# A change to a kernel

A Trainium2 kernel in Tile. Each change is traced through the code before it is run; then its result is given, and at the end why.

## The reference

~~~python
import numpy as np
import jax
import jax.numpy as jnp
def _softmax(x, axis=-1):
    return jax.nn.softmax(x, axis=axis)
def _gelu(x):
    return jax.nn.gelu(x, approximate=True)
def _silu(x):
    return jax.nn.silu(x)
def _sigmoid(x):
    return jax.nn.sigmoid(x)
def _layernorm(x, axis=-1, eps=1e-05):
    m = jnp.mean(x, axis=axis, keepdims=True)
    v = jnp.var(x, axis=axis, keepdims=True)
    return (x - m) / jnp.sqrt(v + eps)
def _scatter_add(tgt, idx, src, axis=0):
    return tgt.at[idx].add(src)
def _segment_sum(src, seg, n):
    return jax.ops.segment_sum(src, seg, n)
kernel_name = 'mk_sandwich_d1_jaxref_r8_c21502'
def setup_inputs(seed: int=0):
    np.random.seed(seed)
    _w = jnp.asarray
    def _L0_attn_setup():
        import jax, jax.numpy as jnp
        import numpy as np
        Q_DIM = 512
        N_HEADS = 32
        HEAD_DIM = 128
        INNER = N_HEADS * HEAD_DIM
        EPS = 1e-06
        def rms_norm(x, w):
            xf = x.astype(jnp.float32)
            var = jnp.mean(xf * xf, axis=-1, keepdims=True)
            return (w.astype(jnp.float32) * xf * jax.lax.rsqrt(var + EPS)).astype(x.dtype)
        key = jax.random.key(seed)
        ks = jax.random.split(key, 12)
        s = 1.0 / np.sqrt(Q_DIM)
        return {'hidden_states': jax.random.normal(ks[0], (2, 256, Q_DIM), dtype=jnp.float32), 'Wq': jax.random.normal(ks[1], (Q_DIM, INNER), dtype=jnp.float32) * s, 'bq': jnp.zeros((INNER,), dtype=jnp.float32), 'Wk': jax.random.normal(ks[2], (Q_DIM, INNER), dtype=jnp.float32) * s, 'bk': jnp.zeros((INNER,), dtype=jnp.float32), 'Wv': jax.random.normal(ks[3], (Q_DIM, INNER), dtype=jnp.float32) * s, 'bv': jnp.zeros((INNER,), dtype=jnp.float32), 'Wo': jax.random.normal(ks[4], (INNER, Q_DIM), dtype=jnp.float32) * s, 'bo': jnp.zeros((Q_DIM,), dtype=jnp.float32), 'gq': jnp.ones((INNER,), dtype=jnp.float32), 'gk': jnp.ones((INNER,), dtype=jnp.float32)}
    _L0_attn_in = _L0_attn_setup()
    def _L0_ffn_setup():
        import jax, jax.numpy as jnp
        import numpy as np
        MAX_THRESHOLD = 1.0 / 8.0
        SCALING = 32.0 / 16.0
        key = jax.random.key(seed)
        ks = jax.random.split(key, 8)
        B_, S, D, O, E, R = (4, 256, 512, 512, 8, 16)
        sd = 1.0 / np.sqrt(D)
        return {'x': jax.random.normal(ks[0], (B_, S, D), jnp.float32), 'W_base': jax.random.normal(ks[1], (O, D), jnp.float32) * sd, 'b_base': jax.random.normal(ks[2], (O,), jnp.float32) * 0.01, 'W_gate': jax.random.normal(ks[3], (E, D), jnp.float32) * sd, 'W_thr': jax.random.normal(ks[4], (1, D), jnp.float32) * sd, 'b_thr': jax.random.normal(ks[5], (1,), jnp.float32) * 0.01, 'A': jax.random.normal(ks[6], (E, R, D), jnp.float32) * sd, 'B': jax.random.normal(ks[7], (O,), jnp.float32)[None, :, None] * jnp.zeros((E, O, R), jnp.float32) + jax.random.normal(jax.random.fold_in(key, 7), (E, O, R), jnp.float32) * (1.0 / np.sqrt(R))}
    _L0_ffn_in = _L0_ffn_setup()
    _d = {'L0_attn_hidden_states': _L0_attn_in['hidden_states'], 'L0_attn_Wq': _L0_attn_in['Wq'], 'L0_attn_bq': _L0_attn_in['bq'], 'L0_attn_Wk': _L0_attn_in['Wk'], 'L0_attn_bk': _L0_attn_in['bk'], 'L0_attn_Wv': _L0_attn_in['Wv'], 'L0_attn_bv': _L0_attn_in['bv'], 'L0_attn_Wo': _L0_attn_in['Wo'], 'L0_attn_bo': _L0_attn_in['bo'], 'L0_attn_gq': _L0_attn_in['gq'], 'L0_attn_gk': _L0_attn_in['gk'], 'L0_ffn_W_base': _L0_ffn_in['W_base'], 'L0_ffn_b_base': _L0_ffn_in['b_base'], 'L0_ffn_W_gate': _L0_ffn_in['W_gate'], 'L0_ffn_W_thr': _L0_ffn_in['W_thr'], 'L0_ffn_b_thr': _L0_ffn_in['b_thr'], 'L0_ffn_A': _L0_ffn_in['A'], 'L0_ffn_B': _L0_ffn_in['B']}
    _x0 = _d['L0_attn_hidden_states']
    _d['L0_attn_hidden_states'] = jax.random.normal(jax.random.fold_in(jax.random.key(seed), 1), (2, 512, 512), dtype=_x0.dtype)
    del _x0
    return _d
def reference(L0_attn_hidden_states, L0_attn_Wq, L0_attn_bq, L0_attn_Wk, L0_attn_bk, L0_attn_Wv, L0_attn_bv, L0_attn_Wo, L0_attn_bo, L0_attn_gq, L0_attn_gk, L0_ffn_W_base, L0_ffn_b_base, L0_ffn_W_gate, L0_ffn_W_thr, L0_ffn_b_thr, L0_ffn_A, L0_ffn_B):
    def _L0_attn_ref(hidden_states, Wq, bq, Wk, bk, Wv, bv, Wo, bo, gq, gk):
        import jax, jax.numpy as jnp
        import numpy as np
        Q_DIM = 512
        N_HEADS = 32
        HEAD_DIM = 128
        INNER = N_HEADS * HEAD_DIM
        EPS = 1e-06
        def rms_norm(x, w):
            xf = x.astype(jnp.float32)
            var = jnp.mean(xf * xf, axis=-1, keepdims=True)
            return (w.astype(jnp.float32) * xf * jax.lax.rsqrt(var + EPS)).astype(x.dtype)
        B, S, _ = hidden_states.shape
        q = hidden_states @ Wq + bq
        k = hidden_states @ Wk + bk
        v = hidden_states @ Wv + bv
        q = rms_norm(q, gq)
        k = rms_norm(k, gk)
        q = q.reshape(B, S, N_HEADS, HEAD_DIM).transpose(0, 2, 1, 3)
        k = k.reshape(B, S, N_HEADS, HEAD_DIM).transpose(0, 2, 1, 3)
        v = v.reshape(B, S, N_HEADS, HEAD_DIM).transpose(0, 2, 1, 3)
        scale = 1.0 / np.sqrt(HEAD_DIM)
        attn = jnp.einsum('bhqd,bhkd->bhqk', q.astype(jnp.float32), k.astype(jnp.float32)) * scale
        attn = jax.nn.softmax(attn, axis=-1)
        out = jnp.einsum('bhqk,bhkd->bhqd', attn, v.astype(jnp.float32))
        out = out.transpose(0, 2, 1, 3).reshape(B, S, INNER).astype(hidden_states.dtype)
        return out @ Wo + bo
    def _L0_ffn_ref(x, W_base, b_base, W_gate, W_thr, b_thr, A, B):
        import jax, jax.numpy as jnp
        import numpy as np
        MAX_THRESHOLD = 1.0 / 8.0
        SCALING = 32.0 / 16.0
        base = jnp.einsum('bsd,od->bso', x, W_base) + b_base
        D = x.shape[-1]
        xf = x.reshape(-1, D)
        gate_logits = jax.nn.softmax(xf @ W_gate.T, axis=-1)
        thresholds = jax.nn.sigmoid(xf @ W_thr.T + b_thr) * MAX_THRESHOLD
        adapted = gate_logits - thresholds
        selected = (adapted >= 0).astype(x.dtype)
        weights = adapted * selected
        wsum = jnp.sum(weights, axis=-1, keepdims=True)
        wsum = jnp.where(wsum == 0, jnp.ones_like(wsum), wsum)
        weights = weights / wsum
        h = jnp.einsum('nd,erd->ner', xf, A)
        moe = jnp.einsum('ner,ne,eor->no', h, weights, B) * SCALING
        out = base + moe.reshape(base.shape)
        return out
    x = L0_attn_hidden_states
    x = x + _layernorm(_L0_attn_ref(_layernorm(x, axis=-1), L0_attn_Wq, L0_attn_bq, L0_attn_Wk, L0_attn_bk, L0_attn_Wv, L0_attn_bv, L0_attn_Wo, L0_attn_bo, L0_attn_gq, L0_attn_gk), axis=-1)
    x = x + _layernorm(_L0_ffn_ref(_layernorm(x, axis=-1), L0_ffn_W_base, L0_ffn_b_base, L0_ffn_W_gate, L0_ffn_W_thr, L0_ffn_b_thr, L0_ffn_A, L0_ffn_B), axis=-1)
    return x
_drawn_inputs = setup_inputs
def setup_inputs(seed=0):
    import zlib
    import numpy as np
    out = dict(_drawn_inputs(seed))
    spreads = {'L0_attn_bq': (0.0, 0.1),
     'L0_attn_bk': (0.0, 0.8),
     'L0_attn_bv': (0.0, 0.1),
     'L0_attn_bo': (0.0, 0.1),
     'L0_attn_gq': (1.0, 0.2),
     'L0_attn_gk': (1.0, 0.2)}
    factors = {'L0_ffn_b_base': 8.0}
    for name, (base, spread) in spreads.items():
        noise = np.random.default_rng([zlib.crc32(name.encode()), seed]).standard_normal(out[name].shape)
        drawn = base * np.exp(spread * noise) if base else spread * noise
        out[name] = jnp.asarray(drawn.astype(out[name].dtype))
    for name, factor in factors.items():
        out[name] = (out[name] * factor).astype(out[name].dtype)
    return out
~~~

## The kernel

This version passes the check below. Parts that the changes do not touch are left out, as marked.

~~~python
from contextlib import ExitStack
import concourse.bass as bass
import concourse.tile as tile
from concourse import mybir
from concourse.bass import ts
from concourse.bass_isa import ReduceOp
from concourse.masks import make_identity
from concourse._compat import with_exitstack
F32 = mybir.dt.float32
AF = mybir.ActivationFunctionType
ALU = mybir.AluOpType
AX = mybir.AxisListType
P = 128
S = 512
D = 512
H = 32
INNER = H * P
NT = S // P
NK = D // P
GH = 4
E, R = 8, 16
ET = mybir.EngineType
IN_ORDER = {ET.PE, ET.DVE, ET.Activation, ET.Pool}
LN_EPS = 1e-5
RMS_EPS = 1e-6
@with_exitstack
def kernel_body(ctx: ExitStack, tc: tile.TileContext, x, wq, wk, wv, wo, vecs, rows, wbase, gates, bexp, out):
    nc = tc.nc
    B = x.shape[0]
    N = H * B
# ... lines 31 to 43 stand in the diff
    def tt(name):
        return tmp.tile([P, 512], F32, tag="tmp", name=name)
    def wide(name):
        return spool.tile([P, NT, 512], F32, tag="wide", name=name)
    turn_of = [0]
    def pt(name, tag=None):
        if tag is None:
            tag = ("ps", "aux")[turn_of[0] % 2]
            turn_of[0] += 1
        return psum.tile([P, 512], F32, tag=tag, name=name)
    def load_x(b, t, name):
        xt = xpool.tile([P, D], F32, tag="x", name=f"{name}{b}_{t}")
        nc.sync.dma_start(out=xt, in_=x[b, ts(t, P), :])
        return xt
    def load_w(src, name):
        w = wpool.tile([P, 4, 512], F32, tag="w", name=name)
        nc.sync.dma_start(out=w, in_=src.rearrange("(c p) f -> p c f", p=P))
        return w
    xs = [[load_x(b, t, "x") for t in range(NT)] for b in range(B)]
    wq0 = load_w(wq[:, ts(0, GH * P)], "w_q0")
    ident = const.tile([P, P], F32, tag="ident", name="ident")
    make_identity(nc, ident)
    ones = const.tile([P, P], F32, tag="ones", name="ones")
    nc.gpsimd.memset(ones, 1.0)
    epst = const.tile([P, 3], F32, tag="epst", name="epst")
    nc.gpsimd.memset(epst[:, 0:1], LN_EPS)
    nc.gpsimd.memset(epst[:, 1:2], RMS_EPS)
    nc.gpsimd.memset(epst[:, 2:3], P * RMS_EPS)
    vec = const.tile([P, 5, H], F32, tag="vec", name="vec")
    nc.sync.dma_start(out=vec, in_=vecs)
    bq, bk, bv = (vec[:, i, :] for i in range(3))
    row = const.tile([P, 2 * D + 1], F32, tag="row", name="row")
    nc.sync.dma_start(out=row, in_=rows.partition_broadcast(P))
    bo_b, bbase_b, bthr = row[:, 0:D], row[:, D : 2 * D], row[:, 2 * D : 2 * D + 1]
    nbthr = const.tile([P, 1], F32, tag="nbthr", name="nbthr")
    def norms(srcs, name):
        waiting = []
        def ready():
            i, mv, rs = waiting.pop(0)
            nc.vector.reciprocal(rs, rs)
            shift = small.tile([P, 1], F32, tag="shift", name=f"shift_{name}_{i}")
            nc.vector.scalar_tensor_tensor(shift, mv[:, 0:1], -1.0, rs, ALU.mult, ALU.mult)
            return i, rs, shift
        for i, src in enumerate(srcs):
            st = small.tile([P, 6], F32, tag="st", name=f"st_{name}_{i}")
            mv = small.tile([P, 2], F32, tag="mv", name=f"mv_{name}_{i}")
            nc.vector.bn_stats(st, src)
            nc.vector.bn_aggr(mv, st)
            rs = small.tile([P, 1], F32, tag="rs", name=f"rs_{name}_{i}")
            nc.scalar.activation(rs, mv[:, 1:2], AF.Sqrt, bias=epst[:, 0:1], scale=1.0)
            waiting.append((i, mv, rs))
            if i > 0:
                yield ready()
        yield ready()
    def norm_transposed(tiles, name, tag):
        n = wide(f"n_{name}")
        pss = [pt(f"nt_{name}_{c}", tag) for c in range(NK)]
        for i, rs, shift in norms(tiles, name):
            nc.scalar.activation(n[:, i, :], tiles[i], AF.Identity, bias=shift, scale=rs)
            for c in range(NK):
                nc.tensor.transpose(pss[c][:, ts(i, P)], n[:, i, ts(c, P)], ident)
        outs = []
        for c in range(NK):
            o = npool.tile([P, 512], F32, tag="nT", name=f"nT_{name}_{c}")
            if c % 2 == 0:
                nc.vector.tensor_copy(o, pss[c])
            else:
                nc.scalar.copy(o, pss[c])
            outs.append(o)
        return outs
    def token_sums(xTs):
        (b11, b21), (b12, b22) = ((xT[0:2], xT[2:4]) for xT in xTs)
        t1, t2, t3, t4 = (
            [xpool.tile([P, 512], F32, tag="x", name=f"t{i + 1}_{c}") for c in range(2)] for i in range(4)
        )
        for c in range(2):
            nc.vector.tensor_tensor(t1[c], b12[c], b11[c], ALU.subtract)
            nc.vector.tensor_tensor(t2[c], b22[c], t1[c], ALU.subtract)
            nc.vector.tensor_tensor(t3[c], b22[c], b12[c], ALU.subtract)
            nc.vector.tensor_tensor(t4[c], b21[c], t2[c], ALU.subtract)
        return [t1, t2, t3, t4]
    def weight_sums(w, name):
        a11, a12, a21, a22 = w[:, 0:2, 0:256], w[:, 2:4, 0:256], w[:, 0:2, 256:512], w[:, 2:4, 256:512]
        out = [vpool.tile([P, 2, 256], F32, tag="v", name=f"s{i + 1}_{name}") for i in range(4)]
        s1, s2, s3, s4 = out
        nc.gpsimd.tensor_tensor(s1, a21, a22, ALU.add)
        nc.gpsimd.tensor_tensor(s2, s1, a11, ALU.subtract)
# ... lines 131 to 137 stand in the diff
        for g in range(G):
            a11, a12, a22, s1, s2, s3, s4 = parts
            if g + 1 < G:
                w = load_w(w_src[:, ts(g + 1, GH * P)], f"w_{name}{g + 1}")
                parts = weight_sums(w, f"{name}{g + 1}")
            def product(i, a, x, j):
                ps = pt(f"p{i}_{name}{g}_{j}")
                for c in range(2):
                    nc.tensor.matmul(ps, a[:, c, ts(j, P)], x[c], start=(c == 0), stop=(c == 1))
                return ps
            def column(v, j):
                return v[:, g * GH + j : g * GH + j + 1]
            def tile_of(what, j):
                return opool.tile([P, 512], F32, tag="o", name=f"{what}_{name}{g}_{j}")
            def head(b, j):
                return pool.tile([P, 512], F32, tag=name, name=f"{name}{b}_{g * GH + j}")
            def keep_it(o, b, j):
                h = g * GH + j
                if b not in begun:
                    begun.add(b)
                    nc.scalar.activation(accs[b], o, AF.Square)
                else:
# ... lines 160 to 167 stand in the diff
            for j in two:
                ps = product(1, a11, xTs[0][0:2], j)
                nc.scalar.activation(u1[j], ps, AF.Identity, bias=column(bias, j), scale=1.0)
            for j in two:
                ps = product(2, a12, xTs[0][2:4], j)
                o = head(0, j)
                nc.vector.tensor_tensor(o, ps, u1[j], ALU.add)
                keep_it(o, 0, j)
            if len(xTs) < B:
# ... lines 177 to 201 stand in the diff
                nc.vector.tensor_tensor(o, ps, u2[j], ALU.add)
                keep_it(o, 1, j)
            yield g
    def attention():
        xTs = [norm_transposed(xs[0], "a0", "aux")]
        nc.vector.tensor_scalar(nbthr, bthr, -1.0, None, ALU.mult)
        gqk = const.tile([P, H], F32, tag="gqk", name="gqk")
        nc.vector.tensor_tensor(gqk, vec[:, 3, :], vec[:, 4, :], ALU.mult)
        same = const.tile([P, 4, 32], F32, tag="same", name="same")
        for i in range(4):
# ... lines 212 to 238 stand in the diff
                nc.tensor.matmul(ssk[:, t : t + 1], acck[b][:, ts(t, P)], ones[:, 0:1], start=True, stop=True)
            nc.scalar.activation(rks[b], ssk[:, 0:NT], AF.Sqrt, bias=epst[:, 2:3], scale=float(P) / INNER)
            nc.vector.reciprocal(rks[b], rks[b])
        vs, wos = {}, {}
# ... lines 243 to 310 stand in the diff
                nc.sync.dma_start(out=v, in_=keptv[b, g, t])
                vs[b, g, t] = v
        qs, kk = {}, {}
        def fetch(i):
            h, b = divmod(i, B)
# ... lines 316 to 326 stand in the diff
            s = wide(f"s{b}_{h}")
            for k in range(NT):
# ... lines 329 to 347 stand in the diff
            nc.vector.transpose(dT, d)
            part = small.tile([P, 16], F32, tag="part", name=f"part{i}")
            nc.vector.tensor_reduce(part, dT.rearrange("p (j r) -> p j r", r=32), AX.X, ALU.add)
            return part
        def reciprocals(i, part):
            psd = pt(f"psd{i}", "ps")
            nc.tensor.matmul(psd[:, 0:16], same.rearrange("p i c -> p (i c)"), part, start=True, stop=True)
            inv = small.tile([P, 16], F32, tag="inv", name=f"inv{i}")
            nc.vector.reciprocal(inv, psd[:, 0:16])
            r = tt(f"r{i}")
            nc.vector.transpose(
                r.rearrange("p (j c) -> p j c", c=32), inv.unsqueeze(2).to_broadcast([P, 16, 32])
            )
            return r
        def below_top(i):
            s, top = ss[i], ms[i]
            nc.vector.tensor_tensor(s, s, top.unsqueeze(1).to_broadcast([P, NT, 512]), ALU.subtract)
        def exponentials(i):
            nc.scalar.activation(ss[i], ss[i], AF.Exp)
        os = {}
        def weighted(i):
            h, b = divmod(i, B)
            g, j = divmod(h, GH)
            po = pt(f"o{b}_{h}", "aux")
            for k in range(NT):
                nc.tensor.matmul(po, vs[b, g, k][:, ts(j, P)], ss[i][:, k, :], start=(k == 0), stop=(k == NT - 1))
            return po
        def divided(i, po, r):
            h, b = divmod(i, B)
            o = opool.tile([P, 512], F32, tag="o", name=f"oh{b}_{h}")
# ... lines 378 to 384 stand in the diff
            for j in range(GH):
# ... lines 386 to 409 stand in the diff
                fetch(i + 3)
            if n == 2:
# ... lines 412 to 441 stand in the diff
        for add in adds:
            add()
        adds = [outward(NG - 1, NT + n, "aux") for n in range(NT)]
        for b in range(B):
            x2 = ys[b * NT : (b + 1) * NT]
            for _ in residual(again[b], x2, f"r{b}"):
                pass
            if b == 0:
                first = ffn(0, x2, wb, gate_sb, bexp_sb)
                next(first)
                for add in adds:
                    add()
                next(first)
            else:
                second = ffn(1, x2, wb, gate_sb, bexp_sb)
                for part in (second, first, first, second, second):
                    next(part)
                for _ in first:
                    pass
                for _ in second:
                    pass
    def residual(xts, ys, name):
        waiting = []
        def add():
            i, rs = waiting.pop(0)
            nc.vector.scalar_tensor_tensor(ys[i], ys[i], rs, xts[i], ALU.mult, ALU.add)
            return i
        for i, rs, shift in norms(ys, name):
            nc.scalar.activation(xts[i], xts[i], AF.Identity, bias=shift, scale=1.0)
            if waiting:
                yield add()
            waiting.append((i, rs))
        yield add()
    def ffn(b, xs, w, gate_sb, bexp_sb):
        xT = norm_transposed(xs, f"f{b}", "ps" if b == 0 else "aux")
        yield
        hs = wide(f"hs{b}")[:, :, 0 : E * R + E + 1]
        for t in range(NT):
            ps = pt(f"hg{b}_{t}", "aux")
            for c in range(NK):
                nc.tensor.matmul(
                    ps[:, 0 : E * R + E + 1], xT[c][:, ts(t, P)], gate_sb[:, c, :], start=(c == 0), stop=(c == NK - 1)
                )
            nc.scalar.copy(hs[:, t, :], ps[:, 0 : E * R + E + 1])
        pss = []
        for t in range(NT):
            ps = pt(f"f{b}_{t}", "ps")
            for c in range(NK):
                nc.tensor.matmul(ps, xT[c][:, ts(t, P)], w[:, c, :], start=(c == 0), stop=False)
            pss.append(ps)
        yield
        def sm(name, n=NT):
            return small.tile([P, n], F32, tag=name, name=f"{name}{b}", bufs=1)
        def per_token(v):
            return v.unsqueeze(2).to_broadcast([P, NT, E])
        gl = hs[:, :, E * R : E * R + E]
        mx = sm("gmx")
        nc.vector.tensor_reduce(mx, gl, AX.X, ALU.max)
        ew = small.tile([P, NT, E], F32, tag="ew", name=f"ew{b}", bufs=1)
        nc.vector.tensor_tensor(ew, gl, per_token(mx), ALU.subtract)
        nc.scalar.activation(ew, ew, AF.Exp)
        thr = sm("thr")
        nc.scalar.activation(thr, hs[:, :, E * R + E], AF.Exp, bias=nbthr, scale=-1.0)
        nc.vector.tensor_scalar(thr, thr, 8.0, 8.0, ALU.mult, ALU.add)
        nc.vector.reciprocal(thr, thr)
        se = sm("gse")
        nc.vector.tensor_reduce(se, ew, AX.X, ALU.add)
        nc.vector.reciprocal(se, se)
        nc.vector.tensor_tensor(ew, ew, per_token(se), ALU.mult)
        nc.vector.tensor_tensor(ew, ew, per_token(thr), ALU.subtract)
        nc.vector.tensor_scalar(ew, ew, 0.0, None, ALU.max)
        ws = sm("gws")
        nc.vector.tensor_reduce(ws, ew, AX.X, ALU.add)
        iz = sm("giz")
        nc.vector.tensor_scalar(iz, ws, 0.0, None, ALU.is_equal)
        nc.vector.tensor_tensor(ws, ws, iz, ALU.add)
        nc.vector.reciprocal(ws, ws)
        nc.vector.tensor_scalar(ws, ws, 2.0, None, ALU.mult)
        nc.vector.tensor_tensor(ew, ew, per_token(ws), ALU.mult)
        pst = pt(f"hT{b}", "aux")
        for t in range(NT):
            hw = tt(f"hw{b}_{t}")
            nc.vector.tensor_tensor(
                hw[:, 0 : E * R].rearrange("p (e r) -> p e r", r=R),
                hs[:, t, 0 : E * R].rearrange("p (e r) -> p e r", r=R),
                ew[:, t, :].unsqueeze(2).to_broadcast([P, E, R]),
                ALU.mult,
            )
            nc.tensor.transpose(pst[:, ts(t, P)], hw[:, 0:P], ident)
        yield
        hT = tt(f"hwT{b}")
        nc.scalar.copy(hT, pst)
        zs = []
        for t in range(NT):
            nc.tensor.matmul(pss[t], hT[:, ts(t, P)], bexp_sb, start=False, stop=True)
            z = vpool.tile([P, 512], F32, tag="v", name=f"z{b}_{t}")
            nc.vector.tensor_tensor(z, pss[t], bbase_b, ALU.add)
            zs.append(z)
        yield
        for t in residual(xs, zs, f"z{b}"):
            nc.sync.dma_start(out=out[b, ts(t, P), :], in_=zs[t])
# ... lines 543 to 548 left out
):
# ... lines 550 to 553 left out
    arrays = {
        "x": L0_attn_hidden_states,
        "wq": L0_attn_Wq,
        "wk": L0_attn_Wk,
        "wv": L0_attn_Wv,
        "wo": L0_attn_Wo,
        "vecs": np.stack([np.asarray(v).reshape(H, P).T for v in head_vectors], axis=1),
        "rows": np.concatenate([np.asarray(v).reshape(-1) for v in (L0_attn_bo, L0_ffn_b_base, L0_ffn_b_thr)]),
        "wbase": np.asarray(L0_ffn_W_base).T,
        "gates": np.concatenate(
            [np.asarray(L0_ffn_A).reshape(E * R, D), np.asarray(L0_ffn_W_gate), np.asarray(L0_ffn_W_thr)], axis=0
        ).T,
        "bexp": np.asarray(L0_ffn_B).transpose(0, 2, 1).reshape(E * R, D),
# ... lines 567 to 570 left out
    args = [nc.dram_tensor(k, v.shape, mybir.dt.from_np(v.dtype), kind="ExternalInput").ap() for k, v in arrays.items()]
    args.append(nc.dram_tensor("out", shape, F32, kind="ExternalOutput").ap())
# ... lines 573 to 576 left out
~~~

## The check

Each version is built for the chip and then run in the instruction-level simulator with its race detector on. The run must end, and the outputs must be finite and agree with the reference within bounds. A version can fail by a data race, a semaphore race, a deadlock, NaN or inf, wrong values, a read of memory that it has not written, or a refusal by the build. The simulator fills memory that was never written with NaN and refuses most reads of bytes that still belong to an earlier tile. Tile gives a tile its slot at its first write; tiles of one tag take their slots in the order in which the code first writes them, while other ready work may be reordered; a deadlock over slots is found when the kernel is built.

## Change 1, to the kernel above

~~~diff
--- before.py
+++ after.py
@@ -31,13 +31,16 @@
     const = ctx.enter_context(tc.tile_pool(name="const", bufs=1))
     xpool = ctx.enter_context(tc.tile_pool(name="xpool", bufs=B * NT))
     npool = ctx.enter_context(tc.tile_pool(name="npool", bufs=B * NK))
-    vpool = ctx.enter_context(tc.tile_pool(name="vpool", bufs=2 * B * NT))
+    ypool = ctx.enter_context(tc.tile_pool(name="ypool", bufs=B * NT))
+    upool = ctx.enter_context(tc.tile_pool(name="upool", bufs=7))
+    vpool = ctx.enter_context(tc.tile_pool(name="vpool", bufs=3 * NT))
     qpool = ctx.enter_context(tc.tile_pool(name="qpool", bufs=5))
     kpool = ctx.enter_context(tc.tile_pool(name="kpool", bufs=5))
-    opool = ctx.enter_context(tc.tile_pool(name="opool", bufs=GH * B + 8))
+    opool = ctx.enter_context(tc.tile_pool(name="opool", bufs=GH * B + 5))
     spool = ctx.enter_context(tc.tile_pool(name="spool", bufs=3))
     tmp = ctx.enter_context(tc.tile_pool(name="tmp", bufs=6))
-    wpool = ctx.enter_context(tc.tile_pool(name="wpool", bufs=4))
+    wpool = ctx.enter_context(tc.tile_pool(name="wpool", bufs=2))
+    hpool = ctx.enter_context(tc.tile_pool(name="hpool", bufs=3))
     small = ctx.enter_context(tc.tile_pool(name="small", bufs=4))
     psum = ctx.enter_context(tc.tile_pool(name="psum", bufs=4, space=bass.MemoryType.PSUM))
     dram = ctx.enter_context(tc.tile_pool(name="dram", bufs=1, space=bass.MemoryType.DRAM))
@@ -131,7 +134,7 @@
         nc.gpsimd.tensor_tensor(s3, a11, a21, ALU.subtract)
         nc.gpsimd.tensor_tensor(s4, a12, s2, ALU.subtract)
         return [a11, a12, a22] + out
-    def project(xTs, sums, w_src, bias, step, name, pool, keep, accs, w, gain=None):
+    def project(xTs, sums, w_src, bias, step, name, pool, keep, accs, w, between=lambda: None):
         G = H // GH
         begun = set()
         parts = weight_sums(w, f"{name}0")
@@ -160,8 +163,6 @@
                     sq = tt(f"sq_{name}{b}_{h}")
                     nc.scalar.activation(sq, o, AF.Square)
                     nc.gpsimd.tensor_tensor(accs[b], accs[b], sq, ALU.add)
-                if gain is not None:
-                    nc.scalar.activation(o, o, AF.Copy, scale=gain[:, h : h + 1])
                 nc.sync.dma_start(out=keep[b, h], in_=o)
             two = range(2)
             u1 = [tile_of("u1", j) for j in two]
@@ -177,25 +178,30 @@
                 xTs.append(norm_transposed(xs[1], "a1", "aux"))
                 sums.extend(token_sums(xTs))
             t1, t2, t3, t4 = sums
+            between()
             u2 = [tile_of("u2", j) for j in two]
             for j in two:
                 ps = product(6, s2, t2, j)
                 nc.vector.tensor_tensor(u2[j], ps, u1[j], ALU.add)
+            between()
             u3 = [tile_of("u3", j) for j in two]
             for j in two:
                 ps = product(7, s3, t3, j)
                 nc.vector.scalar_tensor_tensor(u3[j], ps, column(step, j), u2[j], ALU.add, ALU.add)
+            between()
             for j in two:
                 ps = product(4, a22, t4, j)
                 o = head(0, j + 2)
                 nc.vector.tensor_tensor(o, ps, u3[j], ALU.add)
                 keep_it(o, 0, j + 2)
+            between()
             for j in two:
                 ps = product(5, s1, t1, j)
                 o = head(1, j + 2)
                 nc.vector.tensor_tensor(o, ps, u3[j], ALU.add)
                 nc.vector.tensor_tensor(u2[j], ps, u2[j], ALU.add)
                 keep_it(o, 1, j + 2)
+            between()
             for j in two:
                 ps = product(3, s4, xTs[1][2:4], j)
                 o = head(1, j)
@@ -212,27 +218,56 @@
             rows32 = slice(32 * i, 32 * i + 32)
             for j in range(4):
                 nc.vector.tensor_copy(same[rows32, j, :], ident[rows32, rows32])
-        rqs = [const.tile([P, 512], F32, tag=f"rq{b}", name=f"rq{b}") for b in range(B)]
+        rqs = [ypool.tile([P, 512], F32, tag="y", name=f"rq{b}") for b in range(B)]
         rks = [const.tile([P, NT], F32, tag=f"rk{b}", name=f"rk{b}") for b in range(B)]
         keptq = dram.tile([B, H, P, 512], F32, tag="q", name="keptq")
         keptk = dram.tile([B, H, P, 512], F32, tag="k", name="keptk")
-        accq = [const.tile([P, 512], F32, tag=f"accq{b}", name=f"accq{b}") for b in range(B)]
-        acck = [const.tile([P, 512], F32, tag=f"acck{b}", name=f"acck{b}") for b in range(B)]
+        G = GH * B
+        NG = H // GH
+        accq = [ypool.tile([P, 512], F32, tag="y", name=f"accq{b}") for b in range(B)]
+        acck = [ypool.tile([P, 512], F32, tag="y", name=f"acck{b}") for b in range(B)]
         steps = const.tile([P, 2, H], F32, tag="steps", name="steps")
         for i in range(2):
             of, to = (v.rearrange("p (g j) -> p g j", j=GH) for v in (vec[:, i, :], steps[:, i, :]))
             nc.vector.tensor_tensor(to[:, :, 0:2], of[:, :, 2:4], of[:, :, 0:2], ALU.subtract)
+        keptw = dram.tile([NG // 2, 4, 2, P, 512], F32, tag="w", name="keptw")
+        wvq = wv.rearrange("(k c p) (q f) -> k c p q f", p=P, c=2, f=512)
+        def value_sums(p, c):
+            a11, a12, a21, a22 = ws = [kpool.tile([P, 512], F32, tag="k", name=f"a{i}_v{p}_{c}") for i in range(4)]
+            for w, (q, k) in zip(ws, ((0, 0), (0, 1), (1, 0), (1, 1))):
+                nc.sync.dma_start(out=w, in_=wvq[k, c, :, 2 * p + q, :])
+            s1, s3, s4 = a22, a21, a12
+            s2 = kpool.tile([P, 512], F32, tag="k", name=f"s2_v{p}_{c}")
+            nc.gpsimd.tensor_tensor(s1, a21, a22, ALU.add)
+            nc.gpsimd.tensor_tensor(s2, s1, a11, ALU.subtract)
+            nc.gpsimd.tensor_tensor(s3, a11, a21, ALU.subtract)
+            nc.gpsimd.tensor_tensor(s4, a12, s2, ALU.subtract)
+            for i, w in enumerate((s1, s2, s3, s4)):
+                nc.sync.dma_start(out=keptw[p, i, c], in_=w)
+        keptqs = dram.tile([B, H, P, 512], F32, tag="qs", name="keptqs")
+        def scaled(i):
+            h, b = divmod(i, B)
+            q = qpool.tile([P, 512], F32, tag="q", name=f"qr{b}_{h}")
+            nc.sync.dma_start(out=q, in_=keptq[b, h])
+            nc.vector.scalar_tensor_tensor(q, q, gqk[:, h : h + 1], rqs[b], ALU.mult, ALU.mult)
+            nc.sync.dma_start(out=keptqs[b, h], in_=q)
+        pending = []
+        def scale_some():
+            for _ in range(2):
+                if pending:
+                    scaled(pending.pop(0))
         sums4 = []
-        for _ in project(xTs, sums4, wq, bq, steps[:, 0, :], "q", qpool, keptq, accq, wq0, gqk):
-            pass
+        for g in project(xTs, sums4, wq, bq, steps[:, 0, :], "q", qpool, keptq, accq, wq0):
+            value_sums(g // 2, g % 2)
         wk0 = load_w(wk[:, ts(0, GH * P)], "w_k0")
-        for g in project(xTs, sums4, wk, bk, steps[:, 1, :], "k", kpool, keptk, acck, wk0):
+        for g in project(xTs, sums4, wk, bk, steps[:, 1, :], "k", kpool, keptk, acck, wk0, between=scale_some):
             if g == 0:
                 for b in range(B):
                     ssq = pt(f"ssq{b}")
                     nc.tensor.matmul(ssq, ones, accq[b], start=True, stop=True)
                     nc.scalar.activation(rqs[b], ssq, AF.Sqrt, bias=epst[:, 1:2], scale=1.0 / INNER)
                     nc.vector.reciprocal(rqs[b], rqs[b])
+                pending.extend(range(N))
         def key_scales(b):
             ssk = pt(f"ssk{b}")
             for t in range(NT):
@@ -243,68 +278,55 @@
         def load_wo(g):
             wos[g] = load_w(wo[ts(g, GH * P), :], f"wo{g}")
         keptv = dram.tile([B, H // GH, NT, P, 512], F32, tag="v", name="keptv")
-        def value_weights(p):
-            wa, wb = (load_w(wv[:, ts(2 * p + i, GH * P)], f"wv{2 * p + i}") for i in range(2))
-            a11, a12, a21, a22 = ([w[:, i + c, :] for c in range(2)] for w in (wa, wb) for i in (0, 2))
-            s1, s2, s3, s4 = (
-                [vpool.tile([P, 512], F32, tag="v", name=f"s{i + 1}_v{p}_{c}") for c in range(2)] for i in range(4)
-            )
-            for c in range(2):
-                nc.gpsimd.tensor_tensor(s1[c], a21[c], a22[c], ALU.add)
-                nc.gpsimd.tensor_tensor(s2[c], s1[c], a11[c], ALU.subtract)
-                nc.gpsimd.tensor_tensor(s3[c], a11[c], a21[c], ALU.subtract)
-                nc.gpsimd.tensor_tensor(s4[c], a12[c], s2[c], ALU.subtract)
-            return a11, a12, a22, s1, s2, s3, s4
         def values():
             t1, t2, t3, t4 = sums4
             (b11, b21), (_, b22) = ((xT[0:2], xT[2:4]) for xT in xTs)
-            parts = value_weights(0)
-            for p in range(H // GH // 2):
-                a11, a12, a22, s1, s2, s3, s4 = parts
-                for tiles in ((0, 1), (2, 3)):
-                    def product(i, a, x, t):
-                        ps = pt(f"v{i}_{p}_{t}")
-                        for c in range(2):
-                            nc.tensor.matmul(ps, x[c][:, ts(t, P)], a[c], start=(c == 0), stop=(c == 1))
-                        return ps
-                    def tile_of(what, t):
-                        return opool.tile([P, 512], F32, tag="o", name=f"{what}_v{p}_{t}")
-                    def keep(b, half, t, ps, u):
-                        o = tile_of(f"o{b}{half}", t)
-                        nc.vector.tensor_tensor(o, ps, u, ALU.add)
-                        nc.sync.dma_start(out=keptv[b, 2 * p + half, t], in_=o)
-                    u1, u2, u3 = {}, {}, {}
-                    for t in tiles:
-                        ps = product(1, a11, b11, t)
-                        u1[t] = tile_of("u1", t)
-                        nc.scalar.copy(u1[t], ps)
-                    yield
-                    for t in tiles:
-                        keep(0, 0, t, product(2, a12, b21, t), u1[t])
-                    yield
-                    for t in tiles:
-                        ps = product(6, s2, t2, t)
-                        u2[t] = tile_of("u2", t)
-                        nc.vector.tensor_tensor(u2[t], ps, u1[t], ALU.add)
-                    yield
-                    for t in tiles:
-                        ps = product(7, s3, t3, t)
-                        u3[t] = tile_of("u3", t)
-                        nc.vector.tensor_tensor(u3[t], ps, u2[t], ALU.add)
-                    yield
-                    for t in tiles:
-                        keep(0, 1, t, product(4, a22, t4, t), u3[t])
-                    yield
-                    for t in tiles:
-                        ps = product(5, s1, t1, t)
-                        keep(1, 1, t, ps, u3[t])
-                        nc.vector.tensor_tensor(u2[t], ps, u2[t], ALU.add)
-                    if tiles[0] > 0 and p + 1 < H // GH // 2:
-                        parts = value_weights(p + 1)
-                    yield
-                    for t in tiles:
-                        keep(1, 0, t, product(3, s4, b22, t), u2[t])
-                    yield
+            def weights(p, i):
+                w = hpool.tile([P, 2, 512], F32, tag="h", name=f"w{i}_v{p}")
+                if i in (1, 2, 4):
+                    q, k = ((0, 0), (0, 1), None, (1, 1))[i - 1]
+                    nc.sync.dma_start(out=w, in_=wvq[k, :, :, 2 * p + q, :].rearrange("c p f -> p c f"))
+                else:
+                    nc.sync.dma_start(out=w, in_=keptw[p, {5: 0, 6: 1, 7: 2, 3: 3}[i]].rearrange("c p f -> p c f"))
+                return w
+            order = ((1, b11), (2, b21), (6, t2), (7, t3), (4, t4), (5, t1), (3, b22))
+            todo = [(p, tiles, i, x) for p in range(NG // 2) for tiles in ((0, 1), (2, 3)) for i, x in order]
+            ws = [weights(p, i) for p, _, i, _ in todo[0:2]]
+            u1, u2, u3 = {}, {}, {}
+            for n, (p, tiles, i, x) in enumerate(todo):
+                w = ws.pop(0)
+                if n + 2 < len(todo):
+                    ws.append(weights(todo[n + 2][0], todo[n + 2][2]))
+                for t in tiles:
+                    ps = pt(f"v{i}_{p}_{t}", "aux")
+                    for c in range(2):
+                        nc.tensor.matmul(ps, x[c][:, ts(t, P)], w[:, c, :], start=(c == 0), stop=(c == 1))
+                    def tile_of(what):
+                        return upool.tile([P, 512], F32, tag="u", name=f"{what}_v{p}_{t}")
+                    def exits(i=i, p=p, t=t, ps=ps, tile_of=tile_of):
+                        def keep(b, half, u):
+                            o = tile_of(f"o{b}{half}")
+                            nc.vector.tensor_tensor(o, ps, u, ALU.add)
+                            nc.sync.dma_start(out=keptv[b, 2 * p + half, t], in_=o)
+                        if i == 1:
+                            u1[t] = tile_of("u1")
+                            nc.scalar.copy(u1[t], ps)
+                        elif i == 2:
+                            keep(0, 0, u1[t])
+                        elif i == 6:
+                            u2[t] = u1[t]
+                            nc.vector.tensor_tensor(u2[t], ps, u1[t], ALU.add)
+                        elif i == 7:
+                            u3[t] = tile_of("u3")
+                            nc.vector.tensor_tensor(u3[t], ps, u2[t], ALU.add)
+                        elif i == 4:
+                            keep(0, 1, u3[t])
+                        elif i == 5:
+                            keep(1, 1, u3[t])
+                            nc.vector.tensor_tensor(u2[t], ps, u2[t], ALU.add)
+                        else:
+                            keep(1, 0, u2[t])
+                    yield exits
         def fetch_v(b, g):
             for t in range(NT):
                 v = vpool.tile([P, 512], F32, tag="v", name=f"v{b}_{g}_{t}")
@@ -316,11 +338,8 @@
             k = kpool.tile([P, 512], F32, tag="k", name=f"kh{b}_{h}")
             nc.sync.dma_start(out=k, in_=keptk[b, h])
             q = qpool.tile([P, 512], F32, tag="q", name=f"qh{b}_{h}")
-            nc.sync.dma_start(out=q, in_=keptq[b, h])
+            nc.sync.dma_start(out=q, in_=keptqs[b, h])
             qs[i], kk[i] = q, k
-        def scaled(i):
-            h, b = divmod(i, B)
-            nc.gpsimd.tensor_tensor(qs[i], qs[i], rqs[b], ALU.mult)
         ss, ms = {}, {}
         def scores(i):
             h, b = divmod(i, B)
@@ -329,19 +348,23 @@
                 ps = pt(f"pss{b}_{h}_{k}", "ps")
                 nc.tensor.matmul(ps, kk[i][:, ts(k, P)], qs[i], start=True, stop=True)
                 nc.scalar.activation(s[:, k, :], ps, AF.Copy, scale=rks[b][:, k : k + 1])
-            m = tt(f"m{b}_{h}")
+            ss[i] = s
+        def top_of(i):
+            if i == N:
+                return
+            s = ss[i]
+            m = tt(f"m{i}")
             nc.vector.tensor_tensor(m, s[:, 0, :], s[:, 1, :], ALU.max)
             nc.vector.tensor_tensor(m, m, s[:, 2, :], ALU.max)
             nc.vector.tensor_tensor(m, m, s[:, 3, :], ALU.max)
-            top = tt(f"top{b}_{h}")
-            nc.gpsimd.partition_all_reduce(top, m, P, ReduceOp.max)
-            ss[i], ms[i] = s, top
+            ms[i] = tt(f"top{i}")
+            nc.gpsimd.partition_all_reduce(ms[i], m, P, ReduceOp.max)
         def sums(i):
             s = ss[i]
             d = tt(f"d{i}")
-            nc.gpsimd.tensor_tensor(d, s[:, 0, :], s[:, 1, :], ALU.add)
-            nc.gpsimd.tensor_tensor(d, d, s[:, 2, :], ALU.add)
-            nc.gpsimd.tensor_tensor(d, d, s[:, 3, :], ALU.add)
+            nc.vector.tensor_tensor(d, s[:, 0, :], s[:, 1, :], ALU.add)
+            nc.vector.tensor_tensor(d, d, s[:, 2, :], ALU.add)
+            nc.vector.tensor_tensor(d, d, s[:, 3, :], ALU.add)
             return d
         def turned(i, d):
             dT = tt(f"dT{i}")
@@ -378,7 +401,7 @@
             nc.vector.tensor_tensor(o, po, r, ALU.mult)
             nc.scalar.activation(o, o, AF.Identity, bias=bv[:, h : h + 1], scale=1.0)
             os[b, h] = o
-        ys = [xpool.tile([P, 512], F32, tag="x", name=f"y{n}") for n in range(B * NT)]
+        ys = [ypool.tile([P, 512], F32, tag="y", name=f"y{n}") for n in range(B * NT)]
         def outward(g, n, tag=None):
             b, t = divmod(n, NT)
             ps = pt(f"psy{b}_{g}_{t}", tag or "aux")
@@ -386,24 +409,21 @@
                 o = os[b, g * GH + j]
                 nc.tensor.matmul(ps, o[:, ts(t, P)], wos[g][:, j, :], start=(j == 0), stop=(j == GH - 1))
             return lambda: nc.vector.tensor_tensor(ys[n], ps, bo_b if g == 0 else ys[n], ALU.add)
-        G = GH * B
-        NG = H // GH
         v_steps = values()
-        steps_of_v, kept_back = 7 * 2 * NG // 2, 14
-        for n in range(steps_of_v - kept_back):
-            next(v_steps)
-            if n in (1, 2):
-                key_scales(n - 1)
-            if n == steps_of_v - kept_back - 6:
+        for n in range(28):
+            next(v_steps)()
+            if n in (2, 4):
+                key_scales(n // 2 - 1)
+            if n == 12:
                 for i in range(3):
                     fetch(i)
-                for i in range(2):
-                    scaled(i)
-            if n == steps_of_v - kept_back - 4:
+            if n == 18:
                 scores(0)
-        for b in range(B):
-            fetch_v(b, 0)
-        po = d = None
+                top_of(0)
+                for b in range(B):
+                    fetch_v(b, 0)
+        left = 28 * (NG // 2 - 1)
+        po = None
         for i in range(N):
             g, n = divmod(i, G)
             if i + 3 < N:
@@ -412,30 +432,33 @@
                 load_wo(g)
             if n >= G - 2 and g + 1 < NG:
                 fetch_v(n - G + 2, g + 1)
-            if i + 2 < N:
-                scaled(i + 2)
+            part = turned(i - 1, sums(i - 1)) if i > 0 else None
             below_top(i)
             if i + 1 < N:
                 scores(i + 1)
             exponentials(i)
-            for _ in range(14 * (i + 1) // G - 14 * i // G if i < G else 0):
-                next(v_steps)
+            if i > 0:
+                divided(i - 1, po, reciprocals(i - 1, part))
+            exits = []
+            want = 28 * (i + 1) // G if i < G else 28 + 56 * (i + 1 - G) // (5 * G)
+            while left and 84 - left < want:
+                exits.append(next(v_steps))
+                left -= 1
             adds = [outward(g - 1, n)] if g > 0 else []
-            part = turned(i - 1, d) if i > 0 else None
-            for add in adds:
-                add()
-            last, po = po, weighted(i)
-            if i > 0:
-                divided(i - 1, last, reciprocals(i - 1, part))
-            d = sums(i)
-        divided(N - 1, po, reciprocals(N - 1, turned(N - 1, d)))
+            top_of(i + 1)
+            for work in exits + adds:
+                work()
+            po = weighted(i)
+        divided(N - 1, po, reciprocals(N - 1, turned(N - 1, sums(N - 1))))
         again = [[kpool.tile([P, 512], F32, tag="k", name=f"xr{b}_{t}") for t in range(NT)] for b in range(B)]
         for b in range(B):
             for t in range(NT):
                 nc.sync.dma_start(out=again[b][t], in_=x[b, ts(t, P), :])
         wb = load_w(wbase, "wb")
-        we = wpool.tile([P, 4 * 512], F32, tag="w", name="we")
-        bexp_sb, gate_sb = we[:, 0:D], we[:, D : D + NK * (E * R + E + 1)].rearrange("p (c f) -> p c f", c=NK)
+        bexp_sb = hpool.tile([P, 2, 512], F32, tag="h", name="bexp_sb")[:, 0, :]
+        gate_sb = hpool.tile([P, 1024], F32, tag="h", name="gate_sb")[:, 0 : NK * (E * R + E + 1)].rearrange(
+            "p (c f) -> p c f", c=NK
+        )
         nc.sync.dma_start(out=gate_sb, in_=gates.rearrange("(c p) f -> p c f", p=P))
         nc.sync.dma_start(out=bexp_sb, in_=bexp)
         adds = [outward(NG - 1, n, "ps") for n in range(NT)]
~~~

### Trace

1. The hunks in the diff's order.
- Pools: new `ypool` (8), `upool` (7) and `hpool` (3). `vpool` goes 16 to 12, `opool` 16 to 13, `wpool` 4 to 2.
- `project`: `gain` is gone, and `between()` is called five times per group.
- `attention` setup: `rqs`, `accq` and `acck` move to tag "y". `value_sums` writes DRAM `keptw`. `scaled` writes DRAM `keptqs`.
- `values()`: now yields an exit closure per (product, t). It uses tags "h" and "u" and PSUM tag "aux".
- `fetch` reads `keptqs`, `top_of` is split out of `scores`, and `sums` moves to the vector engine.
- Main loops: 28 first value steps with `fetch_v` at n == 18, then a new quota for the remaining 84.
- `ys` moves to `ypool`. `bexp_sb` and `gate_sb` move to `hpool`.

2. Space, by difference in KiB per partition. Added: `ypool` 16, `upool` 14, `hpool` 3 x 4 = 12. Removed: `vpool` 8, `opool` 6, `wpool` 16, and six 2 KiB tiles from `const` = 12. That is 42 added against 42 removed, so the total equals that of the version that builds.

3. `value_sums`: does overwriting in place lose an operand? `s1, s3, s4 = a22, a21, a12`. S1 = a21 + a22 goes into a22. S2 = s1 - a11 takes its own tile. S3 = a11 - a21 goes into a21 after its last other use. S4 = a12 - s2 goes into a12. All four sums are right. The live tiles are 4 + 1 = 5, which fits `kpool` at 5. Group yields 0..7 give (p, c) from (0,0) to (3,1), so `keptw` is filled. All operands are SBUF, legal for gpsimd.

4. `scaled`: is every `keptqs[b, h]` written before `fetch`? `pending` is filled after g = 0. Groups 1..7 give 7 x 5 x 2 = 70 pops, and 64 are needed. `rqs` is computed at g = 0 before any pop. The gain and the rms factor are both multiplied in, and squares are taken of the ungained `o` as before. Closed by 70 >= 64.

5. Tag "y": `rqs`, `accq` and `acck` are six tiles. `ys[0]` is first written in trip 8 by `outward(0, 0)`, long after the last reads of all six by `scaled` and `key_scales`. Eight slots then hold the eight `ys`.

6. Tag "h": at trip n the tiles n, n+1 and n+2 are live, three in all, and tile n-1 has had its last matmul. Tag "w": `wos[g]` loads at n == 2 while `wos[g-1]` is in use, two slots; `project` likewise holds two. Tag "u": two u1 (aliased as u2), two u3, and transient outputs, inside seven.

7. PSUM "aux" has four banks. Trip 0 takes 3 value steps, trip 1 takes 7 - 3 = 4, with no `outward` while g == 0. From i = 8 on there are one or two steps plus one `outward`. `po` of the previous trip is read by `divided` before these are written, and `weighted(i)` comes after the exits. No slot cycle is visible.

8. Tag "o": eight `os` of the previous group plus three new ones by n = 3 make 11, then four are released by `outward(g-1, 3)`. Thirteen suffices. Tag "v": at n = 6 four slots are free. At n = 7 the tiles of (0, g) were last read by `weighted(8g+6)`, which stands earlier. That closes too.

9. What does `values()` write by which step? `todo` for p = 0 has tiles (0,1) then (2,3), in product order 1, 2, 6, 7, 4, 5, 3, with one yield for each t.
- Steps 0,1: u1. Steps 2,3: `keep(0, 0)`, writing `keptv[0, 0, 0..1]`.
- Steps 4..11: products 6, 7, 4, 5. Steps 12,13: product 3, `keep(1, 0)`, writing `keptv[1, 0, 0..1]`.
- Steps 14,15: u1 for t = 2,3. Steps 16,17: `keptv[0, 0, 2..3]`.
- Steps 18..25: products 6, 7, 4, 5. Steps 26,27: `keptv[1, 0, 2..3]`.

10. When does the first fetch read? The loop runs `next(v_steps)()` for n in 0..27, and inside `if n == 18:` stand `scores(0)`, `top_of(0)` and `for b in range(B): fetch_v(b, 0)`. So after steps 0..18 the loads of `keptv[0, 0, 0..3]` and `keptv[1, 0, 0..3]` are issued. The batch-0 loads are covered by steps 2, 3, 16 and 17. For batch 1, t = 0,1 come from steps 12,13, but t = 2,3 are written only by steps 26,27, eight steps later in the code. Could the dependency tracking save it? It orders accesses as the code issues them. The read precedes the write, so the write is made to wait for the read. The DMA therefore reads 2 x 128 x 512 floats of DRAM that nothing has written. `weighted(1)` then uses `vs[1, 0, 2]` and `vs[1, 0, 3]` as stationary operands.

11. Are the later fetches sound? Groups 2 and 3 need p = 1, steps 0..27 of the 84, done by i = 7. Group 4 of batch 1 is fetched at trip 31, when the quota after trip 30 is 28 + 56*23//40 = 60 >= 56, sound. Group 6 of batch 1 is fetched at trip 47, before that trip's steps. The quota after trip 46 is 28 + 56*39//40 = 82, so steps 82,83 (`keptv[1, 6, 2..3]`) are still to come. The same fault occurs a second time.

12. Closure check: `tile_of` takes p and t late, but only for a name; the indices in `keep` are bound by defaults. The Trainium skill does not say whether repeated names matter, and nothing rests on it here.

13. Weighing. No slot cycle, space refusal or illegal operand was found, so the build should finish. The fault of step 10 is certain on every schedule, since program order itself puts the read first. It should be met as a read of never-written DRAM. If it is not caught there, the NaN fill spreads through `weighted(1)` to the output, so E is the near alternative. Forecast: failure by reading `keptv[1, 0, 2..3]` before it is written.

Verdict before the run: it reads memory that it has not written, or goes out of bounds (chance of passing: 4 in 100).

### Result

The version produced NaN or inf.

~~~text
NonfiniteError: keptv_2541 has 65536 nan elements, 100%
~~~

## Trying a fix

Steps 10 and 11. The named tensor is `keptv`, and 65536 = 128 x 512 is one `[P, 512]` block, likely `keptv[1, 0, 2]`, wholly unwritten. Each `fetch_v` for batch 1 must follow its last `keep`, both for group 0 and for group 6.

~~~diff
--- before.py
+++ after.py
@@ -421,6 +421,6 @@
                 scores(0)
                 top_of(0)
-                for b in range(B):
-                    fetch_v(b, 0)
+                fetch_v(0, 0)
+        fetch_v(1, 0)
         left = 28 * (NG // 2 - 1)
         po = None
@@ -441,5 +441,5 @@
                 divided(i - 1, po, reciprocals(i - 1, part))
             exits = []
-            want = 28 * (i + 1) // G if i < G else 28 + 56 * (i + 1 - G) // (5 * G)
+            want = 28 * (i + 1) // G if i < G else 28 + 56 * (i + 1 - G) // (5 * G - 1)
             while left and 84 - left < want:
                 exits.append(next(v_steps))
~~~

Batch 1 of group 0 is fetched after all 28 steps. The quota after trip 46 becomes 28 + 56 * 39 // 39 = 84, before the fetch at trip 47; group 4 has 61 against 56. A trip still takes at most two steps, so "aux" peaks as before, and no pool grows. Tag "v" keeps its order. The remaining risk is a wrong value that the NaN hid. Chance of passing: 88 in 100.

The patched version passed the check.

The run bears out the order fault: the NaN is gone and the outputs agree with the reference, though the patched version was not run on a chip. The patch cures it and keeps the change. In the code's order batch 1's first loads now stand behind value steps 19 to 27, while batch 0 keeps its early fetch. The two hunks ran together, so neither is proven alone. The statement that a trip takes at most two steps holds only from trip 8 on: trips 0 to 7 take three or four, with the old quota and the new one alike.

## Why change 1 failed

The deciding rule is that a load of DRAM placed before the store of the same bytes gets the old contents. It comes from the code order with Tile's dependency tracking, which makes the later store wait for the load. Before the change, `steps_of_v - kept_back` was 56 - 14 = 42 steps of two tiles each, so groups 0 to 5 were stored before the first `fetch_v`. The 14 kept back ended in trip 7, long before groups 6 and 7 were fetched.

On a chip. The loads would take whatever the DRAM held, and `weighted(1)` would multiply by it (not run).

The trace in hindsight. The forecast had the right cause and the right lines, but the report took the form that step 13 kept as its near alternative. Step 10 decided it, resting on the step table of step 9.

Step 13 is false in "should be met as a read of never-written DRAM": the check reported nan elements. Its alternative, NaN spreading "through `weighted(1)` to the output", also misplaces the report, since the message names `keptv` itself.

Step 5 is false in giving the last reads of all six tiles to `scaled` and `key_scales`: `accq` is last read by the matmul into `ssq` at g == 0, which is earlier still, so the closure stands. Step 7 is false in "From i = 8 on there are one or two steps": the value steps end in trip 47, and later trips take none, which only lowers the need for banks.

These numbers recount correctly: 42 KiB against 42, 70 pops for 64, quotas 60 and 82. The failing run does not test step 11's second fault, which the code order alone shows. The pass of the patched version bears out the slot closures of steps 5 to 8.

To carry over. When a change interleaves a producer that stores to DRAM with fetches of those tiles, list the step that writes each index and compare the last one with the issue point of every fetch, including quota-driven ones in later trips.
